# A change to a kernel

A Trainium2 kernel in raw Bass. Each change is traced through the code before it is run; then its result is given, and at the end why.

## The inputs

From the reference program:

~~~python
kernel_name = 'mk_macaron_d1_jaxref_r8_10a83b'
~~~

The reference program's inputs, by name, type and shape:

~~~text
L0_attn_x: float32 [16, 512, 128]
L0_attn_Wq: float32 [128, 128]
L0_attn_bq: float32 [128]
L0_attn_Wk: float32 [128, 128]
L0_attn_bk: float32 [128]
L0_attn_Wv: float32 [128, 128]
L0_attn_bv: float32 [128]
L0_attn_Wo: float32 [128, 128]
L0_attn_bo: float32 [128]
L0_attn_rel_emb: float32 [511, 8]
L0_ffn_ln_gamma: float32 [128]
L0_ffn_ln_beta: float32 [128]
L0_ffn_router_w: float32 [8, 128]
L0_ffn_gate_up_w: float32 [8, 768, 128]
L0_ffn_down_w: float32 [8, 128, 384]
L0_ffn_shared_gate_up_w: float32 [256, 128]
L0_ffn_shared_down_w: float32 [128, 128]
~~~

## The kernel

This version passes the check below. Parts that the changes do not touch are left out, as marked.

~~~python
from contextlib import ExitStack
import numpy as np
import concourse.bass as bass
from concourse import mybir
F32 = mybir.dt.float32
F32R = mybir.dt.float32r
BF16 = mybir.dt.bfloat16
I32 = mybir.dt.int32
U32 = mybir.dt.uint32
ALU = mybir.AluOpType
ACT = mybir.ActivationFunctionType
AX = mybir.AxisListType.X
P = 128
D = 128
B, L = 16, 512
TOK = B * L
NT = TOK // P
JT = L // P
NB = NT // JT
E, FF, SFF = 8, 384, 128
TOPK = 2
FC = FF // P
TR = 2 * P
REG = TOK + TR
ET = (TOPK * TOK) // TR + E
DX = D + 1
NPAD = (TR // P) * E
SPARE = NPAD + (TR // P) * (ET - (TOPK * TOK) // TR)
JP = 2 * JT
H, HD = 16, 8
MAXLEN = 256
LN_EPS = 1e-5
A8 = 8
NQ = L // A8
GT = 16
NG = NQ // GT
RELW = L + NQ - 1
KEYS32 = L // 32
REC = 3 * L
RING = 3
NPAIR = 3
BANKS = 2 * NPAIR
NS = 4
AHEAD = 2
VAT = (5, 13)
XT = 14
class Sems:
    def __init__(self, nc, ctx, prefix):
        self.nc, self.ctx, self.prefix, self.made = nc, ctx, prefix, {}
    def __call__(self, name):
        if name not in self.made:
            self.made[name] = self.ctx.enter_context(self.nc.semaphore(f"{self.prefix}_{name}"))
        return self.made[name]
def wait(eng, *pairs):
    pairs = [(s, v) for s, v in pairs if not (isinstance(v, int) and v <= 0)]
    for _, v in pairs:
        if not isinstance(v, int):
            eng.compute_val(v)
    for s, v in pairs:
        eng.wait_ge(s, v)
class Step:
    def __init__(self, lap, r):
        self.i, self.r = lap, r
    def n(self, off=0):
        return self.i * 4 + (self.r + off)
    def slot(self, off=0, ring=4):
        return (self.r + off) % ring
    def lap(self, off=0):
        return self.i + (self.r + off) // 4
    def pairs(self, off):
        return self.i * 2 + ((self.r + off) // 2 + 1)
    def pair(self, off):
        return (self.r + off) // 2 % 2
    def on(self, off, count):
        return not isinstance(self.i, int) or 0 <= self.n(off) < count
# ... lines 76 to 83 left out
class Chain:
    def __init__(self, eng, sem, base):
        self.eng, self.sem, self.base, self.k = eng, sem, base, 0
    def __call__(self, ins, hold=True):
        ins.then_inc(self.sem, 1)
        self.k += 1
        if hold:
            wait(self.eng, (self.sem, self.base + self.k))
def flat(ap):
    return ap.rearrange("p a b -> p (a b)")
def build(nc, T):
    with ExitStack() as top:
        def sb(ctx, name, shape, dt=F32):
            return ctx.enter_context(nc.sbuf_tensor(name, shape, dt))
        def ps(ctx, name, shape):
            return ctx.enter_context(nc.psum_tensor(name, shape, F32))
        def dram(name, shape):
            return nc.dram_tensor(name, shape, F32).ap()
        XR = sb(top, "residual", [P, NT, D])
# ... lines 103 to 113 left out
        K = dict(nc=nc, T=T, sb=sb, ps=ps, XR=XR, ident=ident, mhalf=mhalf, eps=eps, k1e=k1e, ke2=ke2, gam=gam, bet=bet, xd=xd, yd=yd,
                 rec=rec, otd=otd)
        with nc.semaphore("load_in") as s_in, nc.semaphore("load_c") as s_c, nc.Block() as block:
            @block.sync
            def _(sp):
                xv = T["x"].rearrange("(n p) d -> p n d", p=P)
                for q in range(4):
                    sp.dma_start(XR[:, 16 * q:16 * q + 16, :], xv[:, 16 * q:16 * q + 16, :]).then_inc(s_in, 16)
                sp.wait_ge(s_in, 64)
            @block.scalar
            def _(act):
                act.dma_start(ident[:], T["ident"]).then_inc(s_c, 16)
                act.dma_start(gam[:], T["gamma"]).then_inc(s_c, 16)
                act.dma_start(bet[:], T["beta"]).then_inc(s_c, 16)
                act.wait_ge(s_c, 48)
            @block.vector
            def _(dve):
                for dst, value in ((mhalf, -0.5), (eps, LN_EPS), (k1e, 1.0 + LN_EPS), (ke2, LN_EPS * LN_EPS)):
                    nc.vector.memset(dst[:], value)
        ffn(K, "f1", False)
        attention(K)
        ffn(K, "f2", True)
def ffn(K, tag, last):
    nc, sb = K["nc"], K["sb"]
    with ExitStack() as c:
        R = dict(
            DD=sb(c, tag + "_pdiff", [P, NT]),
# ... lines 141 to 152 left out
def dispatch(K, tag, R, add_attention):
    nc, T, sb, ps, XR, ident, gam, bet, mhalf, k1e, ke2, xd = (
        K[k] for k in ("nc", "T", "sb", "ps", "XR", "ident", "gam", "bet", "mhalf", "k1e", "ke2", "xd"))
    DD, run, Wh, Wl, Wd = (R[k] for k in ("DD", "run", "Wh", "Wl", "Wd"))
    tag = tag + "d"
    WCH = E * 2 * FF // NB
    with ExitStack() as c:
# ... lines 160 to 177 left out
        M = [sb(c, f"{tag}_M{q}", [P, JP, E], BF16) for q in range(2)]
# ... lines 179 to 186 left out
        psR = ps(c, tag + "_psR", [P, L])
# ... lines 188 to 195 left out
        S = Sems(nc, c, tag)
# ... lines 197 to 204 left out
        KA, KC, KD, KE = 8, JT, 18, 8
        NW = 10 + 2 * add_attention
        block = c.enter_context(nc.Block())
        @block.sync
        def _(sp):
            for dst, src in ((rT, "routerT"), (w8, "w8"), (erow, "erow"), (tri, "tri"), (ones, "ones"),
                             (sgT, "shG"), (suT, "shU"), (sdT, "shD")):
                sp.dma_start(dst[:], T[src]).then_inc(s_w, 16)
            sp.dma_start(run[:], T["erow"]).then_inc(s_w, 16)
            sp.dma_start(tid[:], T["tid"]).then_inc(s_w, 16)
            if add_attention:
                sp.dma_start(wo[:], T["WoT"]).then_inc(s_w, 16)
                sp.dma_start(bo[:], T["bo"]).then_inc(s_w, 16)
            sp.dma_start(Wf[:], T["WguT"]).then_inc(s_wf, 16)
            sp.dma_start(Wd[:], T["WdT"]).then_inc(s_wf, 16)
            if add_attention:
                def emit(st_):
                    if st_.on(0, NB):
                        wait(sp, (s_o, st_.n(-3)))
                        sp.dma_start(Os[st_.slot()][:], K["otd"][bass.ds(st_.n(), 1), :, :].rearrange(
                            "a p n -> (a p) n")).then_inc(s_os[st_.slot()], 16)
                run_steps(sp, 0, NB, 4, NB, emit)
            sp.wait_ge(s_wf, 32)
        @block.gpsimd
        def _(pool):
            tt = nc.gpsimd.tensor_tensor
            pool.wait_ge(s_w, 16 * NW)
            def emit(s):
                if s.on(0, NB):
                    wait(pool, (s_A, KA * s.n(1)))
                    tt(ve[:], mv[s.slot()][:, :, 1], k1e[:], ALU.mult).then_inc(s_rs, 1)
                    wait(pool, (s_rs, 3 * s.n() + 1))
                    tt(vf[:], ve[:], ke2[:], ALU.add).then_inc(s_rs, 1)
                    wait(pool, (s_rs, 3 * s.n() + 2), (s_C, KC * s.n(-3)))
                    tt(rs[s.slot()][:], vf[:], mhalf[:], ALU.pow).then_inc(s_rs, 1)
                if s.on(-3, NB):
                    wait(pool, (s_nb, s.n(-2)), (s_id, TOPK * s.n(-2)), (s_E, KE * s.pairs(-3)))
                if s.on(-2, NB):
                    wait(pool, (s_C, KC * s.n(-1)))
                    for k in range(TOPK):
                        nc.gpsimd.tensor_copy(n0[k][s.slot(-2)][:, :, D].bitcast(U32),
                                              tid[:, k, bass.ds(JT * s.n(-2), JT)]).then_inc(s_id, 1)
                if s.on(-3, NB):
                    q = s.slot(-3)
                    for j in range(JT):
                        for k in range(TOPK):
                            at = s.slot(-3, 2) * JT + j
                            pool.indirect_dma_start(
                                xd, bass.IndirectOffsetOnAxis(idx[s.pair(-3)][:, k, at:at + 1], 0),
                                n0[k][q][:, j, :], None).then_inc(s_sc[q], 16)
            run_steps(pool, 0, NB + 3, 4, NB, emit)
            for q in range(4):
                pool.wait_ge(s_sc[q], 16 * TOPK * JT * (NB // 4))
        @block.vector
        def _(dve):
# ... lines 260 to 263 left out
            def bc(col):
                return col.unsqueeze(2).broadcast_to([P, JP, E])
            w8b = w8[:].unsqueeze(1).broadcast_to([P, JP, E])
            def emit(s):
                route = s.r % 2 == 1 and s.on(-3, NB)
                if add_attention and s.on(0, NB):
                    x = XR[:, bass.ds(JT * s.n(), JT), :]
                    wait(dve, (s_o, s.n(1)))
                    tt(x, x, psE[:], ALU.add).then_inc(s_oa, 1)
                    wait(dve, (s_oa, s.n(1)))
# ... lines 274 to 302 left out
                if s.on(-2, NB):
                    wait(dve, (s_sg, s.n(-1)), (s_dn, s.n(-3)))
                    tt(h[s.slot(-2, 2)][:], psU[:], sg[s.slot(-2, 2)][:], ALU.mult).then_inc(s_h, 1)
                if route:
                    m1 = v[:, 3, :]
# ... lines 308 to 311 left out
                    def pick(m, out):
                        ch(nc.vector.reduce_max(m, pr[:], AX))
                        ch(tt(eq[:], pr[:], bc(m), ALU.is_equal))
                        ch(tt(eq[:], eq[:], w8b, ALU.mult))
                        ch(nc.vector.reduce_max(v[:, 5, :], eq[:], AX))
                        ch(tt(out, eq[:], bc(v[:, 5, :]), ALU.is_equal))
# ... lines 318 to 324 left out
                if s.on(-3, NB):
                    x = XR[:, bass.ds(JT * s.n(-3), JT), :]
                    wait(dve, (s_dn, s.n(-2)))
                    nc.vector.scalar_tensor_tensor(out=x, in0=psY[:], scalar=0.5, in1=x,
                                                   op0=ALU.mult, op1=ALU.add).then_inc(s_add, 1)
                if route:
                    ce = Chain(dve, s_E, KE * (s.pairs(-3) - 1))
# ... lines 332 to 342 left out
        def _(act):
            act.wait_ge(s_wf, 32)
            def emit(s):
                if s.r % 2 == 1 and s.on(-3, NB):
                    wait(act, (s_D, KD * (s.pairs(-3) - 1) + 2))
                    nc.scalar.activation(ez[:], z[:], ACT.Exp).then_inc(s_ex, 1)
                if s.on(-1, NB):
                    q = s.slot(-1, 2)
                    wait(act, (s_tp, s.n()), (s_gu, s.n(-2)))
                    nc.scalar.activation(nT[q][:], psT[:], ACT.Identity, bias=bet[:], scale=gam[:]).then_inc(s_nT, 1)
                    q4 = s.slot(-1)
                    wait(act, (s_C, KC * s.n()))
                    nc.scalar.activation(n0[1][q4][:, :, 0:D], n0[0][q4][:, :, 0:D], ACT.Copy).then_inc(s_nb, 1)
                if s.on(-1, NB):
                    wait(act, (s_gu, s.n()), (s_h, s.n(-2)))
                    nc.scalar.activation(sg[q][:], psG[:], ACT.Silu).then_inc(s_sg, 1)
                if s.on(0, NB):
                    w = bass.ds(WCH * s.n(), WCH)
                    nc.scalar.activation(Wh[:, w], Wf[:, w], ACT.Copy).then_inc(s_hi, 1)
            run_steps(act, 0, NB + 2, 4, NB, emit)
        @block.tensor
        def _(pe):
            pe.wait_ge(s_w, 16 * NW)
            pe.wait_ge(s_bf, 2)
            def emit(s):
                if s.on(-1, NB):
                    q4, q = s.slot(-1), s.slot(-1, 2)
                    wait(pe, (s_C, KC * s.n()), (s_nT, s.n(-1)))
                    for j in range(JT):
                        t = nc.tensor.transpose(psT[:, j * P:(j + 1) * P], n0[0][q4][:, j, 0:D], ident[:])
                    t.then_inc(s_tp, 1)
                    wait(pe, (s_nT, s.n()), (s_D, KD * (s.pairs(-1) - 2)))
                    for j in range(JT):
                        at = (q * JT + j) * E
                        t = nc.tensor.matmul(psL[s.pair(-1)][:, at:at + E], nT[q][:, j * P:(j + 1) * P], rT[:],
                                             start=True, stop=True)
                    t.then_inc(s_lg, 1)
                    wait(pe, (s_sg, s.n(-1)), (s_h, s.n(-1)))
                    nc.tensor.matmul(psG[:], sgT[:], nT[q][:], start=True, stop=True)
                    nc.tensor.matmul(psU[:], suT[:], nT[q][:], start=True, stop=True).then_inc(s_gu, 1)
                if s.on(-2, NB):
                    q = s.slot(-2, 2)
                    wait(pe, (s_h, s.n(-1)), (s_add, s.n(-2)))
                    for j in range(JT):
                        t = nc.tensor.matmul(psY[:, j, :], h[q][:, j * P:(j + 1) * P], sdT[:], start=True, stop=True)
                    t.then_inc(s_dn, 1)
                if s.r % 2 == 1 and s.on(-3, NB):
                    m = M[s.pair(-3)]
                    wait(pe, (s_D, KD * s.pairs(-3)), (s_E, KE * (s.pairs(-3) - 1)))
                    nc.tensor.matmul(psR[:, 0:JP * E], trib[:], flat(m[:]), start=True, stop=False,
                                     skip_group_check=True)
                    for j in range(JP):
                        r = nc.tensor.matmul(psR[:, (j + 1) * E:(JP + 1) * E], onesb[:],
                                             m[:, j:j + 1, :].broadcast_to([P, JP - j, E]), start=False,
                                             stop=j == JP - 1, skip_group_check=True)
                    r.then_inc(s_rk, 1)
                if add_attention and s.on(1, NB):
                    oproj(s, 1)
            def oproj(s, off):
                q = s.slot(off)
                wait(pe, (s_os[q], 16 * (s.lap(off) + 1)), (s_oa, s.n(off)))
                nc.tensor.matmul(psE[:], ones[0:1, :], bo[:].unsqueeze(1).broadcast_to([1, JT, D]), start=True,
                                 stop=False, skip_group_check=True)
                for j in range(JT):
                    t = nc.tensor.matmul(psE[:, j, :], Os[q][:, j * P:(j + 1) * P], wo[:], start=False,
                                         stop=j == JT - 1, skip_group_check=True)
                t.then_inc(s_o, 1)
            if add_attention:
                oproj(Step(0, 0), 0)
            run_steps(pe, 0, NB + 2, 8, NB - 4 * add_attention, emit)
def tile_map(K, tag, R):
    nc, T, sb, xd = (K[k] for k in ("nc", "T", "sb", "xd"))
    DD, G1, G2, run, tab = (R[k] for k in ("DD", "G1", "G2", "run", "tab"))
    tag = tag + "m"
    with ExitStack() as c:
        erow = sb(c, tag + "_erow", [P, E])
        part = sb(c, tag + "_part", [P, 1])
# ... lines 420 to 431 left out
        S = Sems(nc, c, tag)
# ... lines 433 to 435 left out
        def _(sp):
            for dst, src in ((erow, "erow"), (part, "part"), (lower, "lower"), (tau, "tau"), (sto, "spareto")):
                sp.dma_start(dst[:], T[src]).then_inc(s_w, 16)
            sp.wait_ge(s_sp, 2)
            sp.dma_start(xd[E * REG:, :].rearrange("(c p) d -> p c d", p=P), spare[:, NPAD:, :]).then_inc(s_x, 16)
            sp.wait_ge(s_x, 16)
        @block.scalar
        def _(act):
            nc.scalar.activation(e2[:], DD[:], ACT.Exp).then_inc(s_a, 1)
        @block.gpsimd
        def _(pool):
            nc.gpsimd.memset(spare[:], 0.0).then_inc(s_sp, 1)
            pool.wait_ge(s_sp, 2)
            pool.wait_ge(s_v, 2 * (TR // P))
            for g in range(TR // P):
                for e in range(E):
                    pool.indirect_dma_start(xd, bass.IndirectOffsetOnAxis(pad[:, g, e:e + 1], 0), spare[:, g * E + e, :],
                                            None                                            ).then_inc(s_p, 16)
            pool.wait_ge(s_p, 16 * E * (TR // P))
        @block.vector
        def _(dve):
            ch = Chain(dve, s_v, 0)
            tt, ts = nc.vector.tensor_tensor, nc.vector.tensor_scalar
            cnt, tf, incl = (a[:, k, :] for k in range(3))
            dve.wait_ge(s_w, 80)
            dve.wait_ge(s_sp, 1)
            nc.vector.tensor_copy(spare[:, :, D].bitcast(U32), sto[:]).then_inc(s_sp, 1)
            for g in range(TR // P):
                ch(ts(a[:, 5, :], run[:], part[:], float(g * P), ALU.add, ALU.add))
                ch(nc.vector.tensor_copy(pad[:, g, :], a[:, 5, :]))
            ch(tt(cnt, run[:], erow[:], ALU.subtract))
            ch(ts(ti[:, 0, :], cnt, float(TR - 1), None, ALU.add))
            ch(ts(ti[:, 1, :], ti[:, 0, :], TR.bit_length() - 1, None, ALU.logical_shift_right))
            ch(nc.vector.tensor_copy(tf, ti[:, 1, :]))
            ch(tt(m[:], lower[:], tf.unsqueeze(1).broadcast_to([P, E, E]), ALU.mult))
            ch(nc.vector.reduce_sum(incl, m[:], AX))
            dve.wait_ge(s_a, 1)
            ch(ts(sh[:], e2[:], 1.0, None, ALU.add))
            ch(nc.vector.reciprocal(G2[:], sh[:]))
            ch(ts(G1[:], G2[:], 0.5, None, ALU.mult))
            ch(tt(G2[:], G1[:], e2[:], ALU.mult))
            ex, nb, ok, t0, t1, t2 = (tv[:, k, :] for k in range(6))
            ch(tt(cm[:], tau[:].unsqueeze(2).broadcast_to([1, ET, E]),
                  incl[0:1, :].unsqueeze(1).broadcast_to([1, ET, E]), ALU.is_ge))
            ch(nc.vector.reduce_sum(ex, cm[:], AX))
            ch(tt(cm[:], cm[:], tf[0:1, :].unsqueeze(1).broadcast_to([1, ET, E]), ALU.mult))
            ch(nc.vector.reduce_sum(nb, cm[:], AX))
            ch(ts(ok, ex, float(E), None, ALU.is_lt))
            ch(tt(t0, ex, ok, ALU.mult))
            ch(nc.vector.tensor_copy(tab[:, 0, :], t0))
            ch(ts(t1, ex, float(REG // TR), None, ALU.mult))
            ch(tt(t2, tau[:], nb, ALU.subtract))
            ch(tt(t1, t1, t2, ALU.add))
            ch(ts(t0, tau[:], float(E * REG // TR - (TOPK * TOK) // TR), None, ALU.add))
            ch(tt(t1, t1, t0, ALU.subtract))
            ch(tt(t1, t1, ok, ALU.mult))
            ch(tt(t2, t1, t0, ALU.add))
            ch(nc.vector.tensor_copy(tab[:, 1, :], t2))
def experts(K, tag, R):
    nc, sb, ps, ident, gam, bet, xd, yd = (K[k] for k in ("nc", "sb", "ps", "ident", "gam", "bet", "xd", "yd"))
    tab, Wh, Wl, Wd = (R[k] for k in ("tab", "Wh", "Wl", "Wd"))
    tag = tag + "x"
    NS = TR // P
    with ExitStack() as c:
# ... lines 500 to 514 left out
        S = Sems(nc, c, tag)
# ... lines 516 to 520 left out
        LOOP = (4, ET - 4)
        def expert(eng, s, off):
            return eng.value_load(tab[0:1, 0, bass.ds(s.n(off), 1)], min_val=0, max_val=E - 1)
        @block.sync
        def _(sp):
            def load(s, off):
                q = s.slot(off)
                row = sp.value_load(tab[0:1, 1, bass.ds(s.n(off), 1)], min_val=0, max_val=(E * REG + (SPARE - NPAD) * P) // TR - 1)
                wait(sp, (s_tx, s.n(off - 3)), (s_to, s.n(off - 3)))
                sp.dma_start(Xs[q][:], xd[bass.ds(row * TR, TR), :].rearrange("(g p) d -> p g d", p=P)
                             ).then_inc(s_ld[q], 16)
            for k in range(2):
                load(Step(0, k), 0)
            def emit(s):
                if s.on(2, ET):
                    load(s, 2)
            run_steps(sp, 0, ET, *LOOP, emit)
        @block.gpsimd
        def _(pool):
            nc.gpsimd.memset(none[:], 0).then_inc(s_no, 1)
            pool.wait_ge(s_no, 1)
            def emit(s):
                if s.on(-2, ET):
                    wait(pool, (s_to, s.n(-1)), (s_y, s.n(-1)))
                if s.on(0, ET):
                    q = s.slot()
                    wait(pool, (s_ld[q], 16 * (s.lap() + 1)), (s_st[q], 16 * NS * s.lap()))
                    col = Xs[q][:, :, D].bitcast(U32)
                    nc.gpsimd.tensor_tensor(to[q][:], col, none[:], ALU.add).then_inc(s_to, 1)
                if s.on(-2, ET):
                    q = s.slot(-2)
                    for g in range(NS):
                        pool.indirect_dma_start(yd, bass.IndirectOffsetOnAxis(to[q][:, g:g + 1], 0), Ys[q][:, g, :],
                                                None).then_inc(s_st[q], 16)
            run_steps(pool, 0, ET + 2, 4, ET, emit)
            for q in range(4):
                pool.wait_ge(s_st[q], 16 * NS * (ET // 4))
        @block.tensor
        def _(pe):
            def tx(s, off):
                q = s.slot(off)
                wait(pe, (s_ld[q], 16 * (s.lap(off) + 1)), (s_xf, s.n(off)))
                for g in range(NS):
                    m = nc.tensor.transpose(psX[:, g, :], Xs[q][:, g, 0:D], ident[:])
                m.then_inc(s_tx, 1)
            tx(Step(0, 0), 0)
            def emit(s):
                if s.on(1, ET):
                    tx(s, 1)
                if s.on(0, ET):
                    q = s.slot(0, 2)
                    wait(pe, (s_hl, 3 * s.n(1)))
                    for k in range(FC):
                        for at, (bank, half) in ((k * P, gate_at[k]), (FF + k * P, up_at[k])):
                            dst = psGU[q][bank][:, half, :]
                            wh, wl = (w[:, at:at + P] for w in (Th[q], Tl[q]))
                            nc.tensor.matmul(dst, wh, Xh[q][:], start=True, stop=False)
                            nc.tensor.matmul(dst, wh, Xl[q][:], start=False, stop=False)
                            m = nc.tensor.matmul(dst, wl, Xh[q][:], start=False, stop=True)
                    m.then_inc(s_gu, 1)
                if s.on(-1, ET):
                    q = s.slot(-1, 2)
                    e = expert(pe, s, -1)
                    wait(pe, (s_h, 2 * s.n()), (s_y, s.n(-1)))
                    for k in range(FC):
                        w = Wd[:, bass.ds(e * FC + k, 1), :].rearrange("p o n -> p (o n)")
                        for g in range(NS):
                            m = nc.tensor.matmul(psY[:, g, :], h[q][:, k, g * P:(g + 1) * P], w,
                                                 start=k == 0 and g == 0, stop=k == FC - 1 and g == NS - 1,
                                                 skip_group_check=True)
                    m.then_inc(s_dn, 1)
            run_steps(pe, 0, ET + 1, *LOOP, emit)
        @block.scalar
        def _(act):
            def xf(s, off):
                wait(act, (s_tx, s.n(off + 1)), (s_hl, 3 * s.n(off - 1)))
                nc.scalar.activation(Xf[s.slot(off, 2)][:], flat(psX[:]), ACT.Identity, bias=bet[:], scale=gam[:]
                                     ).then_inc(s_xf, 1)
            def weights(s, off):
                e = expert(act, s, off)
                nc.scalar.activation(Tl[s.slot(off, 2)][:], Wl[:, bass.ds(e * (2 * FF), 2 * FF)].bitcast(F32),
                                     ACT.Copy).then_inc(s_wl, 1)
            for k in range(2):
                weights(Step(0, k), 0)
            xf(Step(0, 0), 0)
            def emit(s):
                if s.on(1, ET):
                    xf(s, 1)
                if s.on(0, ET):
                    q = s.slot(0, 2)
                    wait(act, (s_gu, s.n(1)), (s_h, 2 * s.n(-1)))
                    nc.scalar.activation(sg[q][:, 0:2, :], psGU[q][0][:], ACT.Silu).then_inc(s_sg, 1)
                    nc.scalar.activation(sg[q][:, 2, :], psGU[q][1][:, 0, :], ACT.Silu).then_inc(s_sg, 1)
                if s.on(2, ET):
                    weights(s, 2)
            run_steps(act, 0, ET, *LOOP, emit)
        @block.vector
        def _(dve):
            def hilo(s, off):
                q = s.slot(off, 2)
                e = expert(dve, s, off)
                wait(dve, (s_xf, s.n(off + 1)), (s_gu, s.n(off - 1)))
                nc.vector.tensor_copy(Xh[q][:], Xf[q][:]).then_inc(s_hl, 1)
                nc.vector.tensor_copy(Th[q][:], Wh[:, bass.ds(e * (2 * FF), 2 * FF)].bitcast(F32)).then_inc(s_hl, 1)
                wait(dve, (s_hl, 3 * s.n(off) + 1))
                nc.vector.tensor_tensor(Xl[q][:], Xf[q][:], Xh[q][:].bitcast(F32), ALU.subtract).then_inc(s_hl, 1)
            hilo(Step(0, 0), 0)
            def emit(s):
                if s.on(-2, ET):
                    q4 = s.slot(-2)
                    wait(dve, (s_dn, s.n(-1)), (s_st[q4], 16 * NS * s.lap(-2)))
                    nc.vector.tensor_copy(Ys[q4][:], psY[:]).then_inc(s_y, 1)
                if s.on(1, ET):
                    hilo(s, 1)
                if s.on(0, ET):
                    q = s.slot(0, 2)
                    wait(dve, (s_sg, 2 * s.n() + 1), (s_dn, s.n(-1)))
                    nc.vector.tensor_tensor(h[q][:, 0:2, :], psGU[q][2][:], sg[q][:, 0:2, :], ALU.mult
                                            ).then_inc(s_h, 1)
                    wait(dve, (s_sg, 2 * s.n(1)))
                    nc.vector.tensor_tensor(h[q][:, 2, :], psGU[q][1][:, 1, :], sg[q][:, 2, :], ALU.mult
                                            ).then_inc(s_h, 1)
            run_steps(dve, 0, ET + 2, 8, ET - 4, emit)
def combine(K, tag, R, last):
    nc, T, sb, ps, XR, ident, mhalf, eps, yd, rec = (
        K[k] for k in ("nc", "T", "sb", "ps", "XR", "ident", "mhalf", "eps", "yd", "rec"))
    G1, G2 = R["G1"], R["G2"]
    tag = tag + "c"
    with ExitStack() as c:
        Y = [sb(c, f"{tag}_Y{q}", [P, TOPK, JT, D]) for q in range(4)]
        S = Sems(nc, c, tag)
# ... lines 652 to 654 left out
        KC, KA = 2 * JT, 2 * JT
# ... lines 656 to 673 left out
        def _(sp):
            if not last:
                for dst, src in ((wq, "WqT"), (wk, "WkT"), (wv, "WvT"), (bq, "bq"), (bk, "bk"), (bv, "bv")):
                    sp.dma_start(dst[:], T[src]).then_inc(s_w, 16)
            yv = yd[0:TOPK * TOK, :].rearrange("(k n p) d -> p k n d", k=TOPK, p=P)
            def load(s, off):
                q = s.slot(off)
                wait(sp, (s_cb, KC * s.n(off - 3)))
                for k in range(TOPK):
                    sp.dma_start(Y[q][:, k, :, :], yv[:, k, bass.ds(JT * s.n(off), JT), :]).then_inc(s_ga[q], 16)
            for k in range(2):
                load(Step(0, k), 0)
            def emit(s):
                if s.on(2, NB):
                    load(s, 2)
                if last and s.on(-1, NB):
                    wait(sp, (s_cb, KC * s.n()))
                    ov = T["out"].rearrange("(n p) d -> p n d", p=P)[:, bass.ds(JT * s.n(-1), JT), :]
                    sp.dma_start(ov, XR[:, bass.ds(JT * s.n(-1), JT), :]).then_inc(s_st[s.slot(-1)], 16)
                if not last and s.on(-3, NB):
                    q, b = s.slot(-3), s.n(-3)
                    wait(sp, (s_f, 3 * s.n(-2)), (s_r, s.n(-2)))
                    sp.dma_start(rec[bass.ds(b, 1), :, :].rearrange("a p n -> (a p) n"), rc[q][:]
                                 ).then_inc(s_st[q], 16)
            run_steps(sp, 0, NB + 3, 4, NB - 4, emit)
            for q in range(4):
                sp.wait_ge(s_st[q], 16 * (NB // 4))
        @block.gpsimd
        def _(pool):
            if last:
                return
            def emit(s):
                if s.on(-1, NB):
                    q = s.slot(-1)
                    wait(pool, (s_A, KA * s.n()))
                    nc.gpsimd.tensor_tensor(ve[:], mv[q][:, :, 1], eps[:], ALU.add).then_inc(s_rs, 1)
                    wait(pool, (s_rs, 2 * s.n(-1) + 1), (s_C, JT * s.n(-3)))
                    nc.gpsimd.tensor_tensor(rs[q][:], ve[:], mhalf[:], ALU.pow).then_inc(s_rs, 1)
            run_steps(pool, 0, NB + 1, 4, NB, emit)
        @block.vector
        def _(dve):
            def emit(s):
                if s.on(-1, NB):
                    q = s.slot(-1)
                    wait(dve, (s_ga[q], 16 * TOPK * (s.lap(-1) + 1)))
                    for k, gate in ((0, G1), (1, G2)):
                        for j in range(JT):
                            t = JT * s.n(-1) + j
                            x = XR[:, bass.ds(t, 1), :].rearrange("p o d -> p (o d)")
                            nc.vector.scalar_tensor_tensor(out=x, in0=Y[q][:, k, j, :], scalar=gate[:, bass.ds(t, 1)],
                                                           in1=x, op0=ALU.mult, op1=ALU.add).then_inc(s_cb, 1)
                        wait(dve, (s_cb, KC * s.n(-1) + JT * (k + 1)))
                if last:
                    return
                if s.on(-1, NB):
                    wait(dve, (s_A, KA * s.n(-1)))
                if s.on(-2, NB):
                    q = s.slot(-2)
                    wait(dve, (s_rs, 2 * s.n(-1)), (s_tp, s.n(-3)))
                    for j in range(JT):
                        nc.vector.tensor_scalar(xn[s.slot(-2, 2)][:, j, :],
                                                flat(XR[:, bass.ds(JT * s.n(-2) + j, 1), :]),
                                                mv[q][:, j, 0:1], rs[q][:, j:j + 1], ALU.subtract, ALU.mult
                                                ).then_inc(s_C, 1)
                if s.on(-1, NB):
                    for j in range(JT):
                        nc.vector.bn_stats(st[:, j, :], flat(XR[:, bass.ds(JT * s.n(-1) + j, 1), :])).then_inc(s_A, 1)
                    wait(dve, (s_A, KA * s.n(-1) + JT))
                if s.on(-3, NB):
                    q, q2 = s.slot(-3), s.slot(-3, 2)
                    wait(dve, (s_f, 3 * s.n(-2)), (s_st[q], 16 * s.lap(-3)))
                    nc.vector.transpose(rc[q][:, 2 * L:3 * L], Vf[q2][:]).then_inc(s_r, 1)
                if s.on(-1, NB):
                    for j in range(JT):
                        nc.vector.bn_aggr(mv[s.slot(-1)][:, j, :], st[:, j, :]).then_inc(s_A, 1)
            run_steps(dve, 0, NB + 3, 8, NB, emit)
# ... lines 750 to 752 left out
        def _(act):
            act.wait_ge(s_w, 96)
            nc.scalar.activation(bks[:], bk[:], ACT.Copy, scale=isq).then_inc(s_bk, 1)
            act.wait_ge(s_bk, 1)
            def emit(s):
                if s.on(-2, NB):
                    q2 = s.slot(-2, 2)
                    wait(act, (s_tp, s.n(-1)), (s_mm, 3 * s.n(-2)))
                    nc.scalar.activation(xT[:], psT[:], ACT.Copy).then_inc(s_xT, 1)
                    q = s.slot(-2)
                    wait(act, (s_r, s.n(-3)), (s_st[q], 16 * s.lap(-2)))
                    r = rc[q]
                    for n, (dst, bias, scale) in enumerate(((r[:, 0:L], bq, 1.0), (r[:, L:2 * L], bks, isq),
                                                            (Vf[q2][:], bv, 1.0))):
                        wait(act, (s_mm, 3 * s.n(-2) + n + 1))
                        nc.scalar.activation(dst, psQ[n][:], ACT.Identity, bias=bias[:], scale=scale
                                             ).then_inc(s_f, 1)
            run_steps(act, 0, NB + 2, 4, NB, emit)
        @block.tensor
        def _(pe):
            pe.wait_ge(s_w, 96)
            def emit(s):
                if s.on(-2, NB):
                    wait(pe, (s_C, JT * s.n(-1)), (s_xT, s.n(-2)))
                    for j in range(JT):
                        m = nc.tensor.transpose(psT[:, j * P:(j + 1) * P], xn[s.slot(-2, 2)][:, j, :], ident[:])
                    m.then_inc(s_tp, 1)
                    wait(pe, (s_xT, s.n(-1)), (s_f, 3 * s.n(-2)))
                    for n, w in enumerate((wq, wk, wv)):
                        nc.tensor.matmul(psQ[n][:], w[:], xT[:], start=True, stop=True).then_inc(s_mm, 1)
            run_steps(pe, 0, NB + 2, 4, NB, emit)
def attention(K):
    nc, T, sb, ps, rec, otd = (K[k] for k in ("nc", "T", "sb", "ps", "rec", "otd"))
    with ExitStack() as c:
        R = sb(c, "rel_windows", [P, RELW])
        mask = sb(c, "mask_block", [P, A8])
        maskp = sb(c, "mask_query", [P, A8])
        sel = sb(c, "sum_select", [P, P])
        KT = [sb(c, f"keys{s}", [P, 2, L]) for s in range(RING)]
        QA = [sb(c, f"queries_by_head{s}", [P, 2, A8, NQ]) for s in range(RING)]
        QB = [sb(c, f"queries_by_row{s}", [P, 2, A8, NQ]) for s in range(RING)]
        VT = [sb(c, f"values{s}", [P, L]) for s in range(RING)]
        SK = [sb(c, f"stat_keys{s}", [P, 2, A8, A8]) for s in range(NS)]
        SR = [sb(c, f"stat_rel{s}", [P, 2, A8, A8]) for s in range(NS)]
        nmx = [sb(c, f"neg_max{s}", [P, 2]) for s in range(NPAIR)]
        Pr = [sb(c, f"probs{s}", [P, 2, L]) for s in range(NPAIR)]
        PT = [sb(c, f"probs_T{s}", [P, KEYS32, GT, 4, A8]) for s in range(2)]
        W = sb(c, "values_diag", [P, 4, KEYS32, 4, HD])
        rs = sb(c, "row_sum", [P, 2, GT])
        rr = sb(c, "row_recip", [P, 2, GT])
        X = sb(c, "recip_spread", [P, GT, A8])
        ri = sb(c, "recip_out", [P, GT, A8])
        OT = [sb(c, f"attn_out{s}", [P, A8, NQ]) for s in range(RING)]
        psS = [ps(c, f"ps_scores{s}", [P, 2, L]) for s in range(NPAIR)]
        psO = ps(c, "ps_out", [P, GT, A8])
        psR = ps(c, "ps_recip", [P, GT, A8])
        S = Sems(nc, c, "att")
        (s_cn, s_ex, s_qk, s_sc, s_mx, s_p, s_tr, s_wz, s_we, s_pv, s_rr, s_x, s_ri, s_o) = (
            S(x) for x in ("consts", "expanded", "qk", "scores", "max", "probs", "transposed", "wzero",
                           "wexp", "pv", "recip", "spread", "recip_out", "out"))
        s_ot = S("out_st")
        s_in = [S(f"qkv_in{s}") for s in range(RING)]
        NIN = 16 * (2 * A8 + 5)
        NCN = 16 * (2 * A8 + 3)
        block = c.enter_context(nc.Block())
        @block.sync
        def _(sp):
            for a in range(A8):
                off = L - 1 - (NQ - 1) - NQ * a
                for p0 in (a * HD, 64 + a * HD):
                    sp.dma_start(R[p0:p0 + HD, :], T["relT"][:, off:off + RELW]).then_inc(s_cn, 16)
            for dst, src in ((mask, "maska"), (maskp, "maskp"), (sel, "sumsel")):
                sp.dma_start(dst[:], T[src]).then_inc(s_cn, 16)
            def load(b):
                q = b % RING
                def halves(at):
                    return rec[b, :, at:at + L].rearrange("(c p) n -> p c n", c=2)
                for p0 in (0, 64):
                    sp.dma_start(KT[q][p0:p0 + 64, :, :], halves(L)).then_inc(s_in[q], 16)
                qa = QA[q][:].rearrange("p c a t -> p c (a t)")
                sp.dma_start(qa[0:64], halves(0)).then_inc(s_in[q], 16)
                sp.dma_start(qa[64:128, :, 0:L - 1], halves(0)[:, :, 1:L]).then_inc(s_in[q], 16)
                for a in range(A8):
                    p0 = a * HD
                    src = rec[b, :, a * NQ:(a + 1) * NQ].rearrange("(h d) t -> d h t", d=HD)
                    qb = QB[q][:].rearrange("p c h t -> p (c h) t")
                    sp.dma_start(qb[64 + p0:64 + p0 + HD], src).then_inc(s_in[q], 16)
                    sp.dma_start(qb[p0:p0 + HD, :, 0:NQ - 1], src[:, :, 1:NQ]).then_inc(s_in[q], 16)
                sp.dma_start(VT[q][:], rec[b, :, 2 * L:3 * L]).then_inc(s_in[q], 16)
            for b in range(RING):
                load(b)
            for b in range(1, B + 1):
                q = (b - 1) % RING
                sp.wait_ge(s_o, b * NG)
                sp.dma_start(otd[b - 1], OT[q][:].rearrange("p a t -> p (a t)")).then_inc(s_ot, 16)
                sp.wait_ge(s_ot, 16 * b)
                if b + 2 < B:
                    sp.wait_ge(s_sc, b * NQ)
                    sp.wait_ge(s_ex, b * NQ)
                    sp.wait_ge(s_we, 4 * b)
                    load(b + 2)
        @block.gpsimd
        def _(pool):
            pool.wait_ge(s_cn, NCN)
            mk = mask[:].unsqueeze(2).broadcast_to([P, A8, A8]).unsqueeze(1).broadcast_to([P, 2, A8, A8])
            mr = mask[:].unsqueeze(1).broadcast_to([P, A8, A8]).unsqueeze(1).broadcast_to([P, 2, A8, A8])
            mq = maskp[:].unsqueeze(1).broadcast_to([P, GT, A8])
            def spread(G):
                pool.wait_ge(s_rr, G + 1)
                wait(pool, (s_pv, G))
                nc.gpsimd.tensor_tensor(X[:], rr[:, G % 2, :].unsqueeze(2).broadcast_to([P, GT, A8]), mq, ALU.mult
                                        ).then_inc(s_x, 1)
            for b in range(B):
                q = b % RING
                pool.wait_ge(s_in[q], NIN * (b // RING + 1))
                for t in range(0, NQ, 2):
                    u = (b * NQ + t) // 2
                    if u >= NS:
                        pool.wait_ge(s_sc, 2 * (u - NS) + 2)
                    qk = QA[q][:, :, :, t].unsqueeze(2).broadcast_to([P, 2, A8, A8])
                    nc.gpsimd.tensor_tensor(SK[u % NS][:], qk, mk, ALU.mult).then_inc(s_ex, 1)
                    qr = QB[q][:, :, :, t].unsqueeze(3).broadcast_to([P, 2, A8, A8])
                    nc.gpsimd.tensor_tensor(SR[u % NS][:], qr, mr, ALU.mult).then_inc(s_ex, 1)
                    G = (b * NQ + t) // GT - 1
                    if t % GT == XT and G >= 0:
                        spread(G)
            spread(B * NG - 1)
        @block.tensor
        def _(pe):
            pe.wait_ge(s_cn, NCN)
            def values(G, part):
                if part == 0:
                    pe.wait_ge(s_tr, (G + 1) * (GT // 2))
                    wait(pe, (s_o, G))
                    pe.wait_ge(s_we, 4 * (G // NG + 1))
                each = KEYS32 // len(VAT)
                for r in range(part * each, (part + 1) * each):
                    for hh in range(4):
                        nc.tensor.matmul(psO[32 * hh:32 * hh + 32, :, :].rearrange("p t a -> p (t a)"),
                                         W[:, hh, r, :, :].rearrange("p k d -> p (k d)"), PT[G % 2][:, r, :, hh, :],
                                         start=(r == 0), stop=(r == KEYS32 - 1))
                if part == len(VAT) - 1:
                    pe.wait_ge(s_x, G + 1)
                    nc.tensor.matmul(psR[:].rearrange("p t a -> p (t a)"), sel[:],
                                     X[:].rearrange("p t a -> p (t a)"), start=True, stop=True).then_inc(s_pv, 1)
            def keys_part(n, h):
                b, q = n // NQ, n // NQ % RING
                if h == 0:
                    if n % NQ == 0:
                        pe.wait_ge(s_in[q], NIN * (b // RING + 1))
                    pe.wait_ge(s_ex, 2 * (n // 2) + 1)
                    wait(pe, (s_p, n - BANKS + 1))
                out = psS[n // 2 % NPAIR][64 * h:64 * h + 64, n % 2, :]
                p = slice(64 * (n % 2), 64 * (n % 2) + 64)
                m = nc.tensor.matmul(out, SK[n // 2 % NS][p, h, :, :].rearrange("p h a -> p (h a)"), KT[q][p, h, :],
                                     start=True, stop=False)
                if h == 1:
                    m.then_inc(s_qk, 1)
            def rel_part(n, h):
                w0 = NQ - 1 - n % NQ
                if h == 0:
                    pe.wait_ge(s_qk, n + 1)
                    pe.wait_ge(s_ex, 2 * (n // 2) + 2)
                out = psS[n // 2 % NPAIR][64 * h:64 * h + 64, n % 2, :]
                p = slice(64 - 64 * (n % 2), 128 - 64 * (n % 2))
                m = nc.tensor.matmul(out, SR[n // 2 % NS][p, h, :, :].rearrange("p h a -> p (h a)"),
                                     R[p, w0:w0 + L], start=False, stop=True)
                if h == 1:
                    m.then_inc(s_sc, 1)
            for n in range(AHEAD):
                for h in range(2):
                    keys_part(n, h)
            for n in range(B * NQ):
                for h in range(2):
                    if n + AHEAD < B * NQ:
                        keys_part(n + AHEAD, h)
                    rel_part(n, h)
                G = n // GT - 1
                if n % GT in VAT and G >= 0:
                    values(G, VAT.index(n % GT))
            for part in range(len(VAT)):
                values(B * NG - 1, part)
        @block.vector
        def _(dve):
            nc.vector.memset(W[:], 0.0).then_inc(s_wz, 1)
            def transpose(U):
                G, pair = U // (GT // 2), U % (GT // 2)
                dve.wait_ge(s_p, 2 * U + 2)
                if pair == 0:
                    wait(dve, (s_pv, G - 1))
                nc.vector.transpose(PT[G % 2][:, :, 2 * pair:2 * pair + 2, :, :].rearrange("p r i h a -> p r (i h a)"),
                                    Pr[U % NPAIR][:].rearrange("p i (r x) -> p r i x", x=32)).then_inc(s_tr, 1)
            def recip(G):
                dve.wait_ge(s_p, GT * (G + 1))
                nc.vector.reciprocal(rr[:, G % 2, :], rs[:, G % 2, :]).then_inc(s_rr, 1)
            def norm(G):
                b, g = G // NG, G % NG
                dve.wait_ge(s_ri, G + 1)
                nc.vector.tensor_tensor(OT[b % RING][:, :, g * GT:(g + 1) * GT].rearrange("p a t -> p t a"), psO[:],
                                        ri[:], ALU.mult).then_inc(s_o, 1)
            for U in range(B * NQ // 2):
                G, pair = U // (GT // 2) - 1, U % (GT // 2)
                dve.wait_ge(s_sc, 2 * U + 2)
                wait(dve, (s_p, 2 * U + 2 - BANKS))
                nc.vector.reduce_max(nmx[U % NPAIR][:], psS[U % NPAIR][:], AX, negate=True).then_inc(s_mx, 1)
                if U >= 1:
                    transpose(U - 1)
                if pair == 0 and G >= 0:
                    recip(G)
                if pair == GT // 2 - 1 and G >= 0:
                    norm(G)
            transpose(B * NQ // 2 - 1)
            recip(B * NG - 1)
            norm(B * NG - 1)
        @block.scalar
        def _(act):
            def spread_out(G):
                wait(act, (s_o, G))
                act.wait_ge(s_pv, G + 1)
                nc.scalar.activation(ri[:], psR[:], ACT.Copy).then_inc(s_ri, 1)
            for n in range(B * NQ):
                b, U, G, tt = n // NQ, n // 2, n // GT, n % GT
                s = U % NPAIR
                if n % 2 == 0:
                    act.wait_ge(s_mx, U + 1)
                    wait(act, (s_tr, U + 1 - NPAIR))
                if tt == 0:
                    wait(act, (s_rr, G - 1))
                nc.scalar.activation(Pr[s][:, n % 2, :], psS[s][:, n % 2, :], ACT.Exp, bias=nmx[s][:, n % 2:n % 2 + 1],
                                     accum_out=rs[:, G % 2, tt:tt + 1]).then_inc(s_p, 1)
                if tt == GT - 2 and G >= 1:
                    spread_out(G - 1)
                k = n % NQ - GT
                if 0 <= k < 4:
                    q = b % RING
                    act.wait_ge(s_wz, 1)
                    wait(act, (s_pv, b * NG))
                    act.wait_ge(s_in[q], NIN * (b // RING + 1))
                    p = slice(32 * k, 32 * k + 32)
                    src = VT[q][p, :].rearrange("p (r hh d) -> p hh r d", hh=4, d=HD)
                    nc.scalar.activation(W[p, :, :, k, :], src, ACT.Copy).then_inc(s_we, 1)
            spread_out(B * NG - 1)
_F = np.float32
def kernel(**inputs):
    import concourse.bacc as _bacc
    from concourse.bass_utils import run_bass_kernel_spmd as _run
    a = {k[3:]: np.asarray(v) for k, v in inputs.items()}
    gu, dn = a["ffn_gate_up_w"], a["ffn_down_w"]
    sgu, sdn = a["ffn_shared_gate_up_w"], a["ffn_shared_down_w"]
    rel = a["attn_rel_emb"]
    rel = np.concatenate([rel[MAXLEN - 1:], rel, np.repeat(rel[-1:], L - 1 - (MAXLEN - 1), axis=0)])
    arrays = {
        "x": a["attn_x"].reshape(TOK, D),
        "ident": np.eye(P, dtype=_F),
        "w8": np.broadcast_to(np.arange(E, 0, -1, dtype=_F), (P, E)),
        "maska": np.concatenate([np.kron(np.eye(A8, dtype=_F), np.ones((HD, 1), _F))] * 2),
        "maskp": np.tile(np.eye(A8, dtype=_F), (H, 1)),
        "sumsel": np.einsum("kK,hH,ad->khaHKd", np.eye(4, dtype=_F), np.eye(4, dtype=_F), np.ones((A8, HD), _F)).reshape(P, P),
        "gamma": a["ffn_ln_gamma"].reshape(D, 1),
        "beta": a["ffn_ln_beta"].reshape(D, 1),
        "routerT": a["ffn_router_w"].T,
        "erow": np.broadcast_to(np.arange(E, dtype=_F) * _F(REG), (P, E)),
        "tri": np.triu(np.ones((P, P), _F), 1),
        "ones": np.ones((P, P), _F),
        "part": np.arange(P, dtype=_F).reshape(P, 1),
        "tid": np.arange(TOPK * TOK, dtype=np.uint32).reshape(TOPK, NT, P).transpose(2, 0, 1),
        "spareto": (TOPK * TOK + np.arange(SPARE * P, dtype=np.uint32)).reshape(SPARE, P).T,
        "lower": np.broadcast_to(np.tril(np.ones((E, E), _F)), (P, E, E)),
        "tau": np.arange(ET, dtype=_F).reshape(1, ET),
        "shG": sgu[:SFF].T, "shU": sgu[SFF:].T, "shD": sdn.T,
        "WguT": gu.reshape(E * 2 * FF, D).T,
        "WdT": dn.transpose(0, 2, 1).reshape(E * FC, P, D).transpose(1, 0, 2),
        "WqT": a["attn_Wq"].T, "WkT": a["attn_Wk"].T, "WvT": a["attn_Wv"].T,
        "bq": a["attn_bq"].reshape(D, 1), "bk": a["attn_bk"].reshape(D, 1), "bv": a["attn_bv"].reshape(D, 1),
        "WoT": a["attn_Wo"].T.reshape(4, 4, HD, D).transpose(1, 0, 2, 3).reshape(D, D),
        "bo": a["attn_bo"].reshape(1, D),
        "relT": rel.T,
    }
    arrays = {f"in_{k}": np.ascontiguousarray(v) for k, v in arrays.items()}
    nc = _bacc.Bacc("TRN2", target_bir_lowering=False, num_devices=1)
    T = {k[3:]: nc.dram_tensor(k, v.shape, U32 if v.dtype == np.uint32 else F32, kind="ExternalInput").ap()
         for k, v in arrays.items()}
    T["out"] = nc.dram_tensor("out", (TOK, D), F32, kind="ExternalOutput").ap()
    build(nc, T)
    r = _run(nc, [arrays], core_ids=[0])
    return r.results[0]["out"].reshape(B, L, D)
~~~

## The check

Each version is built for the chip and then run in the instruction-level simulator with its race detector on. The run must end, and the outputs must be finite and agree with the reference within bounds. A version can fail by a data race, a semaphore race, a deadlock, NaN or inf, wrong values, a read of memory that it has not written, or a refusal by the build. The simulator fills memory that was never written with NaN and refuses most reads of bytes that still belong to an earlier tile. The race detector takes semaphore waits and drains, with what follows from them, as order. Queue order serves between TensorE's matmuls and transposes, except in the row-tile case below; on another engine it does not order a compute instruction's write after an earlier compute instruction's read, whatever the distance. It also counts as data races, when nothing orders them, two engines on one PSUM bank and 32-partition quadrant, reads included; two matmuls from different row tiles of one tiling mode into one bank and quadrant; and two Pool instructions in which different Q7 cores both read or both write the same 16 partitions, the cores being counted from each operand's start partition. A wait on an engine's compute instruction covers its earlier compute instructions. Most reads of SBUF or PSUM bytes last written under another tensor's name are refused, padding included.

## Change 1, to the kernel above

~~~diff
--- before.py
+++ after.py
@@ -42,8 +42,9 @@
 BANKS = 2 * NPAIR
 NS = 4
 AHEAD = 2
-VAT = (5, 13)
+VAT = (5, 9, 13, 17)
 XT = 14
+NORM = (VAT[-1] - GT) // 2 + 2
 class Sems:
     def __init__(self, nc, ctx, prefix):
         self.nc, self.ctx, self.prefix, self.made = nc, ctx, prefix, {}
@@ -797,15 +798,15 @@
         nmx = [sb(c, f"neg_max{s}", [P, 2]) for s in range(NPAIR)]
         Pr = [sb(c, f"probs{s}", [P, 2, L]) for s in range(NPAIR)]
         PT = [sb(c, f"probs_T{s}", [P, KEYS32, GT, 4, A8]) for s in range(2)]
-        W = sb(c, "values_diag", [P, 4, KEYS32, 4, HD])
+        W = [sb(c, f"values_diag{s}", [P, 4, KEYS32, 4, HD]) for s in range(2)]
         rs = sb(c, "row_sum", [P, 2, GT])
         rr = sb(c, "row_recip", [P, 2, GT])
-        X = sb(c, "recip_spread", [P, GT, A8])
+        X = [sb(c, f"recip_spread{s}", [P, GT, A8]) for s in range(2)]
         ri = sb(c, "recip_out", [P, GT, A8])
         OT = [sb(c, f"attn_out{s}", [P, A8, NQ]) for s in range(RING)]
         psS = [ps(c, f"ps_scores{s}", [P, 2, L]) for s in range(NPAIR)]
-        psO = ps(c, "ps_out", [P, GT, A8])
-        psR = ps(c, "ps_recip", [P, GT, A8])
+        psO = ps(c, "ps_out", [P, 2, GT, A8])
+        psR = ps(c, "ps_recip", [P, 2, GT, A8])
         S = Sems(nc, c, "att")
         (s_cn, s_ex, s_qk, s_sc, s_mx, s_p, s_tr, s_wz, s_we, s_pv, s_rr, s_x, s_ri, s_o) = (
             S(x) for x in ("consts", "expanded", "qk", "scores", "max", "probs", "transposed", "wzero",
@@ -859,8 +860,8 @@
             mq = maskp[:].unsqueeze(1).broadcast_to([P, GT, A8])
             def spread(G):
                 pool.wait_ge(s_rr, G + 1)
-                wait(pool, (s_pv, G))
-                nc.gpsimd.tensor_tensor(X[:], rr[:, G % 2, :].unsqueeze(2).broadcast_to([P, GT, A8]), mq, ALU.mult
+                wait(pool, (s_pv, G - 1))
+                nc.gpsimd.tensor_tensor(X[G % 2][:], rr[:, G % 2, :].unsqueeze(2).broadcast_to([P, GT, A8]), mq, ALU.mult
                                         ).then_inc(s_x, 1)
             for b in range(B):
                 q = b % RING
@@ -883,18 +884,22 @@
             def values(G, part):
                 if part == 0:
                     pe.wait_ge(s_tr, (G + 1) * (GT // 2))
-                    wait(pe, (s_o, G))
+                    wait(pe, (s_o, G - 1))
                     pe.wait_ge(s_we, 4 * (G // NG + 1))
                 each = KEYS32 // len(VAT)
+                w = W[G // NG % 2]
                 for r in range(part * each, (part + 1) * each):
                     for hh in range(4):
-                        nc.tensor.matmul(psO[32 * hh:32 * hh + 32, :, :].rearrange("p t a -> p (t a)"),
-                                         W[:, hh, r, :, :].rearrange("p k d -> p (k d)"), PT[G % 2][:, r, :, hh, :],
+                        nc.tensor.matmul(psO[32 * hh:32 * hh + 32, G % 2, :, :].rearrange("p t a -> p (t a)"),
+                                         w[:, hh, r, :, :].rearrange("p k d -> p (k d)"), PT[G % 2][:, r, :, hh, :],
                                          start=(r == 0), stop=(r == KEYS32 - 1))
                 if part == len(VAT) - 1:
                     pe.wait_ge(s_x, G + 1)
-                    nc.tensor.matmul(psR[:].rearrange("p t a -> p (t a)"), sel[:],
-                                     X[:].rearrange("p t a -> p (t a)"), start=True, stop=True).then_inc(s_pv, 1)
+                    for hh in range(4):
+                        m = nc.tensor.matmul(psR[32 * hh:32 * hh + 32, G % 2, :, :].rearrange("p t a -> p (t a)"),
+                                             sel[:, 32 * hh:32 * hh + 32],
+                                             X[G % 2][:].rearrange("p t a -> p (t a)"), start=True, stop=True)
+                    m.then_inc(s_pv, 1)
             def keys_part(n, h):
                 b, q = n // NQ, n // NQ % RING
                 if h == 0:
@@ -927,14 +932,17 @@
                     if n + AHEAD < B * NQ:
                         keys_part(n + AHEAD, h)
                     rel_part(n, h)
-                G = n // GT - 1
-                if n % GT in VAT and G >= 0:
-                    values(G, VAT.index(n % GT))
-            for part in range(len(VAT)):
-                values(B * NG - 1, part)
+                for part, at in enumerate(VAT):
+                    if (n - at) % GT == 0 and (n - at) // GT >= 1:
+                        values((n - at) // GT - 1, part)
+            for G in range(B * NG - 2, B * NG):
+                for part, at in enumerate(VAT):
+                    if (G + 1) * GT + at >= B * NQ:
+                        values(G, part)
         @block.vector
         def _(dve):
-            nc.vector.memset(W[:], 0.0).then_inc(s_wz, 1)
+            for w in W:
+                nc.vector.memset(w[:], 0.0).then_inc(s_wz, 1)
             def transpose(U):
                 G, pair = U // (GT // 2), U % (GT // 2)
                 dve.wait_ge(s_p, 2 * U + 2)
@@ -948,7 +956,7 @@
             def norm(G):
                 b, g = G // NG, G % NG
                 dve.wait_ge(s_ri, G + 1)
-                nc.vector.tensor_tensor(OT[b % RING][:, :, g * GT:(g + 1) * GT].rearrange("p a t -> p t a"), psO[:],
+                nc.vector.tensor_tensor(OT[b % RING][:, :, g * GT:(g + 1) * GT].rearrange("p a t -> p t a"), psO[:, G % 2, :, :],
                                         ri[:], ALU.mult).then_inc(s_o, 1)
             for U in range(B * NQ // 2):
                 G, pair = U // (GT // 2) - 1, U % (GT // 2)
@@ -959,17 +967,18 @@
                     transpose(U - 1)
                 if pair == 0 and G >= 0:
                     recip(G)
-                if pair == GT // 2 - 1 and G >= 0:
-                    norm(G)
+                if pair == NORM and G >= 1:
+                    norm(G - 1)
             transpose(B * NQ // 2 - 1)
             recip(B * NG - 1)
+            norm(B * NG - 2)
             norm(B * NG - 1)
         @block.scalar
         def _(act):
             def spread_out(G):
                 wait(act, (s_o, G))
                 act.wait_ge(s_pv, G + 1)
-                nc.scalar.activation(ri[:], psR[:], ACT.Copy).then_inc(s_ri, 1)
+                nc.scalar.activation(ri[:], psR[:, G % 2, :, :], ACT.Copy).then_inc(s_ri, 1)
             for n in range(B * NQ):
                 b, U, G, tt = n // NQ, n // 2, n // GT, n % GT
                 s = U % NPAIR
@@ -980,17 +989,18 @@
                     wait(act, (s_rr, G - 1))
                 nc.scalar.activation(Pr[s][:, n % 2, :], psS[s][:, n % 2, :], ACT.Exp, bias=nmx[s][:, n % 2:n % 2 + 1],
                                      accum_out=rs[:, G % 2, tt:tt + 1]).then_inc(s_p, 1)
-                if tt == GT - 2 and G >= 1:
-                    spread_out(G - 1)
-                k = n % NQ - GT
+                if tt == 2 * NORM - 2 and G >= 2:
+                    spread_out(G - 2)
+                k = n % NQ
                 if 0 <= k < 4:
                     q = b % RING
-                    act.wait_ge(s_wz, 1)
-                    wait(act, (s_pv, b * NG))
+                    act.wait_ge(s_wz, 2)
+                    wait(act, (s_pv, (b - 1) * NG))
                     act.wait_ge(s_in[q], NIN * (b // RING + 1))
                     p = slice(32 * k, 32 * k + 32)
                     src = VT[q][p, :].rearrange("p (r hh d) -> p hh r d", hh=4, d=HD)
-                    nc.scalar.activation(W[p, :, :, k, :], src, ACT.Copy).then_inc(s_we, 1)
+                    nc.scalar.activation(W[b % 2][p, :, :, k, :], src, ACT.Copy).then_inc(s_we, 1)
+            spread_out(B * NG - 2)
             spread_out(B * NG - 1)
 _F = np.float32
 def kernel(**inputs):
~~~

### Trace

1. Hunks in order.
- `VAT` becomes (5, 9, 13, 17) and `NORM = (17 - 16)//2 + 2 = 2`.
- `W` and `X` become two tensors each. `psO` and `psR` become [P, 2, 16, 8].
- `spread` waits `s_pv >= G - 1` and writes `X[G % 2]`.
- `values` waits `s_o >= G - 1`, picks `W[G // NG % 2]` and half `G % 2`, and splits the selector matmul into four column blocks.
- The PE loop places parts by `(n - at) % GT`, with a new tail.
- Both `W` are memset. `norm(G - 1)` moves to pair `NORM`, with an extra tail call.
- ACT runs `spread_out(G - 2)` at tt 2, reads half `G % 2`, fills `W[b % 2]` at k = n % NQ, waits `s_wz` 2 and `s_pv >= (b-1)*NG`, and gains a tail call.

2. Space. `W` adds 4·16·4·8·4 = 8192 bytes and `X` adds 512. The attention tensors with XR come to about 185,000 bytes per partition against about 208 KiB, with only small top-level constants unseen. There is room. In PSUM, `psS` takes 3·4096 bytes, six banks. `psO` is 2·16·8·4 = 1024 bytes and `psR` the same, so they fit in what is left.

3. PE placement. KEYS32 = 16 gives `each` = 4, so four parts cover r 0..15. For group G, parts 0 to 3 run at n = 16(G+1)+5, +9, +13, +17. For G = 0 that is 21, 25, 29, 33, and G = 1 starts at 37. Accumulation groups therefore do not interleave. For the last ones, G = 62 part 3 would be at 1025, so it goes to the tail, and G = 63 has all parts from 1029 up in the tail. Each part is issued exactly once.

4. Does the delayed norm deadlock? Let g be the current group on DVE. At U = 8g+2 DVE runs `norm(g-2)`, which needs `s_ri >= g-1`. ACT gives it at n = 16g+2, needing `s_pv >= g-1`, which PE gives at n = 16g+1, and `s_o >= g-2`, from `norm(g-3)` a group earlier. PE at 16g+1 needs `s_x >= g-1`; Pool's `spread(g-2)` sits at t%16 = 14 of group g-1, after `recip(g-2)` at U = 8(g-1). DVE's own `s_sc >= 16g+6` needs `keys_part(16g+7)` on PE, which asks `s_p >= 16g+2`, that is exp 16g+1, before ACT's `spread_out`. No cycle. In the tail, `spread_out(62)` needs `s_o` 62 from `norm(61)` at g = 63, which was issued in the loop.

5. W and X reuse. `W[b % 2]` is refilled after `s_pv >= 4(b-1)`, so all values of batch b-2 are finished. The memset is covered by `s_wz` 2, and `values` waits `s_we >= 4(b+1)`. `VT` is read after `s_in`, and its reload waits `s_we >= 4b`. `X[G % 2]` is rewritten after `s_pv >= G-1`, which covers values(G-2). These close.

6. PT, rr, ri. `transpose(8G)` waits `s_pv >= G-1`, so values(G-2) has left `PT[G % 2]`. At that time PE only has to reach n = 16G+1, and the `reduce_max` before it already needed `s_sc` 16G+4. The same wait covers Pool's read of `rr` for G-2. `ri` has one copy, and `spread_out(G)` waits `s_o >= G`, which is norm(G-1) finished.

7. Selector split. `sel[:, 32hh:32hh+32]` writes partitions 32hh..32hh+31: K = 128, M = 32, legal column tiles. All four share the full row range. The increment sits on the last one, and matmuls complete in program order.

8. Question: may DVE read one half of `psO` while PE writes the other? Both halves belong to one 1024-byte tensor after six whole banks of `psS`. Half 0 is bytes 0..511 and half 1 is 512..1023 of it, in one 2 KiB bank even if the two small tensors are packed together. The Trainium skill's PSUM page says a TensorE write and a VectorE read of one bank and quadrant collide even at disjoint columns, so the parity index gives no protection. While both halves share that bank, only ordering can.

9. Is there ordering? Take g = 2. DVE at U = 18 runs `reduce_max` (`s_sc >= 38`), `transpose(17)`, then `norm(0)`, reading `psO[:, 0]` on all four quadrants. PE at n = 37 runs `keys_part(39)`, `rel_part(37)`, then `values(1, 0)`, writing `psO[:, 1]`.
- PE's waits before that write include: `s_tr >= 16` (transpose 15, at U = 16); `s_o >= 0`, skipped by `wait`; `s_we >= 4`; `s_p >= 34`, which is exp 33 and of DVE needs nothing later than `s_mx` 17, from U = 16; and Pool's `s_ex`, which depends on PE's scores. None includes `norm(0)` at U = 18.
- In reverse, `norm(0)` follows `s_sc >= 38`, signalled by `rel_part(37)`, the instruction just before the value matmuls. It also follows `s_ri >= 1`, from `s_pv` 1 at n = 33. Neither covers `values(1, 0)`.
The pair is unordered in both directions.

10. Do later parts escape? Part 1 at n = 41 follows `keys_part(43)` with `s_p >= 38`: exp 37 needs `s_mx` 19, the `reduce_max` of U = 18, issued before `norm(0)`. Still unordered. In a middle group, g = 30, `values(29, 0)` at n = 485 waits `s_o >= 28`, meaning norm(27), while `norm(28)` is at U = 242: the same gap. In the tail, `values(63, 0)` waits `s_o >= 62` while `norm(62)` may be reading.

11. The old code waited `s_o >= G` before part 0, closing exactly this. For `psR`, the ACT read of G-1 is at ACT n = 16(G+1)+2 and the next write at PE n = 16(G+2)+1, behind `s_p >= 16(G+2)-2`, so in the loop that read is covered.

12. Weighing. Slots, counts and tail are consistent, and values would be right if accesses never met. The structural fault is the halved `psO` bank with the wait relaxed to `G - 1`: DVE's norm read and PE's value matmuls share bank and quadrants with no wait between, from `norm(0)` against `values(1, 0)` on. It does not depend on data. The forecast is a reported data race as a PSUM bank conflict.

Verdict before the run: it fails with a data race (chance of passing: 6 in 100).

### Result

The version failed with a data race.

~~~text
PsumBankConflict: PSUM bank conflict (core 0): DVE READ(ps_out) and the earlier PE WRITE(ps_out) both use PSUM bank 6, partitions 0-31, and nothing orders them: the earlier instruction is PE instruction #2517 and engine DVE is only synchronized with PE instructions through #2504.
Prior Instruction I-8050 :  PE Matmult out=[dt.float32@ps_out_set+128:[[256, 32], [1, 128]]] in=[dt.float32@probs_T1_set+1536:[[8192, 128], [32, 16], [1, 8]], dt.float32@values_diag0_set+96:[[2048, 128], [1, 32]]] start_tensor_calc=False stop_tensor_calc=False tile_size=(128, 32) tile_position=(0, 0) 
Current Instruction I-20566 : DVE TensorTensor wait:S[att_recip_out]>=1 out=[dt.float32@attn_out0_set:[[512, 128], [1, 16], [64, 8]]] in=[dt.float32@ps_out_set:[[256, 128], [1, 128]], dt.float32@recip_out_set:[[128, 128], [1, 128]]] op=AluOpType.mult  update:S[att_out]++1
~~~

## Trying a fix

Steps 8 and 9 found this: the reader is `norm(0)` (`S[att_recip_out]>=1`), and PE #2517, offset +128 on `probs_T1`, belongs to `values(1, 0)`, beyond #2504. Each parity needs its own bank; only two banks remain, so `psO` and `psR` must share them by parity.

~~~diff
--- before.py
+++ after.py
@@ -806,6 +806,6 @@
         OT = [sb(c, f"attn_out{s}", [P, A8, NQ]) for s in range(RING)]
         psS = [ps(c, f"ps_scores{s}", [P, 2, L]) for s in range(NPAIR)]
-        psO = ps(c, "ps_out", [P, 2, GT, A8])
-        psR = ps(c, "ps_recip", [P, 2, GT, A8])
+        psB = ps(c, "ps_out", [P, 2, L // (GT * A8), GT, A8])
+        psO, psR = psB[:, :, 0, :, :], psB[:, :, 1, :, :]
         S = Sems(nc, c, "att")
         (s_cn, s_ex, s_qk, s_sc, s_mx, s_p, s_tr, s_wz, s_we, s_pv, s_rr, s_x, s_ri, s_o) = (
~~~

Each parity now owns one 2 KiB bank. Within it `values(G)`, `spread_out(G)`, `norm(G)` and `values(G + 2)` are chained by `s_pv`, `s_ri` and `s_o`, so the relaxed wait suffices. The selector's start follows the finished value sums, whose data stays. PSUM fills exactly: 12,288 plus 4,096 bytes. The remaining risks are an unseen PSUM tensor at the top level, or a second fault in the delayed tail; both look small. Chance of passing: 88 in 100.

The patched version passed the check.

The pass confirms that one bank per parity closes the fault and that the 4,096 bytes fit; the patched version was not run on a chip. This is a cure: no wait is added and the lag stays. In "offset +128 on `probs_T1`" the offset is `ps_out`'s; that of `probs_T1` is +1536. "Must share" holds only if the lag stays, since `(s_o, G)` would also give order.

## Why change 1 failed

The deciding rule, from the check and the Trainium skill's PSUM page, is that engines need order per bank and quadrant, not per column. Before the change `(s_o, G)` at part 0 completed norm(G-1) before PE wrote `psO` again. A chip would be harmed whenever the two accesses overlap in time: for such overlaps that page reports a collision error and mostly wrong reads even at disjoint columns.

The trace in hindsight. The forecast of a data race was right. Steps 8 and 9 decided it, and the message confirms the shared bank and the pair. Step 10's later pairs hold by the code but were not reported, since the check stopped at the first. Step 11 covers `psR` only "in the loop". In the tail of the failing version nothing orders `spread_out(62)`, reading half 0, before the selector matmuls of `values(63, 3)`, writing half 1, in the same 1024-byte tensor; the check had not reached that pair. The patched version removes this too, because opposite parities of `psR` also lie in different banks.

To carry over. When a PSUM result is double-buffered and the writer's wait for the reader is relaxed by one group, work out in bytes whether the two halves share a 2 KiB bank. If they do, accesses by any two of TensorE, VectorE and ScalarE to that bank in the same 32-partition quadrant still need an order, reads included, even when they touch different halves.
